# A change to a kernel

A Trainium2 kernel in raw Bass. Each change is traced through the code before it is run; then its result is given, and at the end why.

## The reference

~~~python
import numpy as np
import jax
import jax.numpy as jnp
def _softmax(x, axis=-1):
    return jax.nn.softmax(x, axis=axis)
def _gelu(x):
    return jax.nn.gelu(x, approximate=True)
def _silu(x):
    return jax.nn.silu(x)
def _sigmoid(x):
    return jax.nn.sigmoid(x)
def _layernorm(x, axis=-1, eps=1e-05):
    m = jnp.mean(x, axis=axis, keepdims=True)
    v = jnp.var(x, axis=axis, keepdims=True)
    return (x - m) / jnp.sqrt(v + eps)
def _scatter_add(tgt, idx, src, axis=0):
    return tgt.at[idx].add(src)
def _segment_sum(src, seg, n):
    return jax.ops.segment_sum(src, seg, n)
kernel_name = 'mk_rec_standalone_d1_rec_r8_6adf0b'
def setup_inputs(seed: int=0):
    np.random.seed(seed)
    _w = jnp.asarray
    def _rec_inputs():
        import jax
        import jax.numpy as jnp
        _rk = jax.random.key(seed)
        r_x = -0.000611745 + 1.00059 * jax.random.normal(jax.random.fold_in(_rk, 1), (512, 39, 64), jnp.float32)
        return r_x
    r_x = _rec_inputs()
    def _L0_rec_setup():
        import jax, jax.numpy as jnp
        import numpy as np
        B, M, D = (1024, 39, 64)
        H1, H2 = (128, 128)
        def _cin_forward(x, Ws):
            x0 = x
            h = x
            outs = []
            for W in Ws:
                h = jnp.einsum('bid,bjd,ijh->bhd', x0, h, W)
                outs.append(h)
            out = jnp.concatenate(outs, axis=1)
            return out.sum(axis=-1)
        key = jax.random.key(seed)
        kx, k0, k1 = jax.random.split(key, 3)
        x = jax.random.normal(kx, (B, M, D), dtype=jnp.float32)
        W0 = jax.random.uniform(k0, (M, M, H1), minval=-0.05, maxval=0.05, dtype=jnp.float32)
        W1 = jax.random.uniform(k1, (M, H1, H2), minval=-0.05, maxval=0.05, dtype=jnp.float32)
        return {'x': x, 'W0': W0, 'W1': W1}
    _L0_rec_all = _L0_rec_setup()
    _L0_rec_in = {k: v for k, v in _L0_rec_all.items() if k in ('W0', 'W1')}
    del _L0_rec_all
    return {'r_x': r_x, 'L0_rec_W0': _L0_rec_in['W0'], 'L0_rec_W1': _L0_rec_in['W1']}
def reference(r_x, L0_rec_W0, L0_rec_W1):
    import jax
    import jax.numpy as jnp
    def _L0_rec_ref(x, W0, W1):
        import jax, jax.numpy as jnp
        import numpy as np
        B, M, D = (1024, 39, 64)
        H1, H2 = (128, 128)
        def _cin_forward(x, Ws):
            x0 = x
            h = x
            outs = []
            for W in Ws:
                h = jnp.einsum('bid,bjd,ijh->bhd', x0, h, W)
                outs.append(h)
            out = jnp.concatenate(outs, axis=1)
            return out.sum(axis=-1)
        return _cin_forward(x, (W0, W1))
    y = _L0_rec_ref(r_x, L0_rec_W0, L0_rec_W1)
    return y
_drawn_inputs = setup_inputs
def setup_inputs(seed=0):
    import zlib
    import numpy as np
    out = dict(_drawn_inputs(seed))
    spreads = {}
    factors = {}
    for name, (base, spread) in spreads.items():
        noise = np.random.default_rng([zlib.crc32(name.encode()), seed]).standard_normal(out[name].shape)
        drawn = base * np.exp(spread * noise) if base else spread * noise
        out[name] = jnp.asarray(drawn.astype(out[name].dtype))
    for name, factor in factors.items():
        out[name] = (out[name] * factor).astype(out[name].dtype)
    return out
~~~

## The kernel

This version passes the check below.

~~~python
from contextlib import ExitStack
import concourse.bass as bass
from concourse import mybir
F32 = mybir.dt.float32
ALU = mybir.AluOpType
ONE = 20
PLACES = 40
H0 = list(range(20))
H1 = list(range(21, 40))
N0 = list(range(8))
P0 = list(range(8, 20))
P1 = list(range(21, 32))
N1 = list(range(32, 40))
ROWS = 32
ROW0 = (8, 0)
LIST = 230
SLOTS = 115
EXTRAS = 10
OWN = SLOTS - EXTRAS
X_MAIN = 9
X_N1 = 58
X_N0 = 68
X_WORDS = 78
X_PLACES = list(range(11, 20)) + list(range(40)) + list(range(21, 30)) + N1 + [32, 33] + N0 + [0, 1]
COPIES = 20
FOREIGN = list(range(EXTRAS, EXTRAS + 20))
def lists():
    first = [(i, (i - 9 + k) % 20) for i in range(20) for k in range(10)] + [(10 + i, i) for i in range(10)]
    second = [(21 + i, 21 + (i + k) % 19) for i in range(19) for k in range(10)]
    copies = [(20 + i, ONE) for i in range(COPIES)]
    near = [[[(n + i, n + (i + k) % 8) for i in range(8)] + [(n + i, n + i + 4) for i in range(k, k + 2)]
             for k in (0, 2)] for n in (0, 32)]
    first = near[1][0] + first + near[1][1]
    second = copies[:EXTRAS] + near[0][0] + near[0][1] + second + copies[EXTRAS:]
    assert len(first) == len(second) == LIST
    return first, second
def slot_pairs():
    first, second = lists()
    last = LIST - EXTRAS
    return [first[:SLOTS], second[:SLOTS], first[last:] + first[SLOTS:last], second[last:] + second[SLOTS:last]]
def v_tables():
    names = [("A0", l) for l in H0] + [("AN", l) for l in H0]
    names += [("B0", l) for l in H1] + [("BN", l) for l in H1] + [("BX", l) for l in N0]
    return {name: i for i, name in enumerate(names)}
def terms(which, pair):
    table = v_tables()
    a, b = pair
    both = [(a, b)] if a == b else [(a, b), (b, a)]
    if which and a in N0:
        return [(table["BX", l], m) for l, m in both]
    kept = P1 if which else P0
    return [(table["AB"[which] + ("0" if m in kept else "N"), l], m) for l, m in both]
V_ROWS = len(v_tables())
def piece(quarter, row, rows, slot, slots, row_step=1, slot_step=1):
    return quarter, range(row, row + rows * row_step, row_step), range(slot, slot + slots * slot_step, slot_step)
ONES = [[piece(0, ONE - 8, 1, EXTRAS, 105), piece(1, 0, 20, 1, 1)], [piece(2, ONE - 8, 1, EXTRAS, 105), piece(1, 0, 20, 2, 1)],
        [piece(3, ONE, 1, EXTRAS, 105), piece(1, 0, 20, 3, 1)], [piece(1, ONE, 1, FOREIGN[-1] + 1, 85), piece(1, 0, 20, 4, 2)],
        [piece(1, 0, 20, 6, 4)], [piece(3, 0, 20, 0, 5)], [piece(3, 0, 20, 5, 5)]]
NEAR = [[piece(0, 24, 8, 0, 8), piece(0, 25, 4, 8, 1, 2), piece(0, 24, 4, 9, 1, 2),
         piece(2, 24, 8, 0, 2, 1, 4), piece(2, 24, 8, 1, 2, 1, 4), piece(2, 25, 4, 2, 2, 2, 4), piece(2, 25, 4, 8, 1, 2),
         piece(2, 24, 4, 3, 2, 2, 4), piece(2, 24, 4, 9, 1, 2)]]
def height(pieces):
    return sum(len(rows) * len(slots) for _, rows, slots in pieces)
def near_rows(pair_of):
    seen, chunks = set(), []
    for pieces in NEAR:
        rows = []
        for quarter, some_rows, slots in pieces:
            for row in some_rows:
                for slot in slots:
                    a, b = pair_of[quarter][slot]
                    c = row + ROW0[quarter % 2]
                    product = tuple(sorted((a, b, c)))
                    rows.append(None if product in seen else product)
                    seen.add(product)
        chunks.append(rows)
    return chunks
IN_BANK = 4
TURNS = -(-OWN // IN_BANK) + 1
NEAR_TURN = 19
NEAR_STRIPS = [(0, strip, strip) for strip in range(4)]
def first_slot(k):
    return EXTRAS + IN_BANK * (k - (k > NEAR_TURN))
def own_slots(k):
    return [] if k == NEAR_TURN else range(first_slot(k), min(first_slot(k) + IN_BANK, SLOTS))
def mixed_order(pair_of):
    waiting = [[] for _ in range(4)]
    for quarter, steps in enumerate(waiting):
        for k in range(TURNS):
            if k == NEAR_TURN:
                for i, (chunk, _, strip) in enumerate(NEAR_STRIPS):
                    if strip == quarter:
                        steps += [[k, V_ROWS + len(N1) * i + n, chunk, N1[n], 1] for n in range(len(N1))]
                continue
            of = [terms(quarter % 2, pair_of[quarter][j]) for j in own_slots(k)]
            first = len(steps)
            for t in range(2):
                for place, some in enumerate(of):
                    if t >= len(some):
                        continue
                    row, m = some[t]
                    last = steps[-1] if len(steps) > first else None
                    if last and last[1] == row and last[2] + last[4] == place and last[3] + last[4] == m:
                        last[4] += 1
                    else:
                        steps.append([k, row, place, m, 1])
    free, now, order = [0] * 4, 0, []
    while any(waiting):
        behind = min(steps[0][0] for steps in waiting if steps)
        quarter = min((q for q in range(4) if waiting[q] and waiting[q][0][0] <= behind + 1),
                      key=lambda q: (max(free[q], now), -sum(step[4] for step in waiting[q])))
        k, row, place, m, count = waiting[quarter].pop(0)
        order.append((k, quarter, row, place, m, count))
        now = max(free[quarter], now)
        free[quarter] = now + count
    return order
def cin_kernel(nc: bass.Bass, x: bass.AP, u_list: bass.AP, w1: bass.AP, v_first: bass.AP, v_second: bass.AP,
               w0_ones: bass.AP, v_near: bass.AP, out: bass.AP):
    P, ALL_PAIRS, _ = x.shape
    HID = w1.shape[0]
    HALF = P // 2
    PAIRS = 32
    UNIT = 8
    GROUP = 4
    B = 2 * PAIRS
    BATCHES = ALL_PAIRS // PAIRS
    BATCH_UNITS = PAIRS // UNIT
    UNITS = ALL_PAIRS // UNIT
    GROUPS = ALL_PAIRS // GROUP
    BATCH_GROUPS = PAIRS // GROUP
    BANK = 512
    PROD_RING = 4
    X_RING = 6
    PROD = UNIT * 2 * LIST
    XU = UNIT * X_WORDS
    WORDS = 53120
    DIRECT = HID // 8
    PIECES = 8
    PIECE = HID // PIECES
    W1_LOADS = [(0, 1), (1, 2), (2, 4), (4, 8)]
    assert IN_BANK == BANK // HID
    NEAR_WORDS = len(NEAR_STRIPS) * len(N1) * ROWS
    CHUNKS = len(ONES) + len(NEAR)
    ITEMS = SLOTS - EXTRAS + CHUNKS
    ctx = ExitStack()
    with ctx:
        def sem(name):
            return ctx.enter_context(nc.semaphore(name))
        arena = ctx.enter_context(nc.sbuf_tensor("arena", [P, WORDS], F32))
        psum = ctx.enter_context(nc.psum_tensor("psum", [P, 8 * BANK], F32))
        used = [0]
        def take(words):
            at = used[0]
            used[0] += words
            assert used[0] <= WORDS
            return at
        def view(start, *dims, rows=(0, P)):
            return bass.AP(arena, rows[0] * WORDS + start, [[WORDS, rows[1] - rows[0]]] + [[s, n] for s, n in dims])
        def bank_view(start, *dims, rows=(0, P)):
            return bass.AP(psum, rows[0] * 8 * BANK + start,
                           [[8 * BANK, rows[1] - rows[0]]] + [[s, n] for s, n in dims])
        c0 = take(OWN * HID)
        s0 = [take(SLOTS * B) for _ in range(2)]
        take(EXTRAS * B)
        prod0 = take(PROD_RING * PROD)
        x0 = take(X_RING * XU)
        w0_ones0 = take(len(ONES) * HID)
        c_near0 = take(len(NEAR) * HID)
        mask0 = take(1)
        apart0 = take(2 * CHUNKS * B)
        stage0 = take(2 * HID)
        out_sb0 = take(2 * HID)
        v0 = apart0
        v_near0 = v0 + V_ROWS * ROWS
        assert v_near0 + NEAR_WORDS <= WORDS
        v_second0 = s0[0]
        w0_ones_second0 = v_second0 + V_ROWS * ROWS
        v_near_second0 = w0_ones_second0 + len(ONES) * HID
        assert v_near_second0 + NEAR_WORDS <= s0[1]
        w1_0 = s0[1] + EXTRAS * B
        u0 = w1_0 + PLACES * HID
        u_raw0 = u0 + 4 * OWN
        zeros0 = prod0
        assert u_raw0 + 8 * OWN <= prod0
        u_loaded = [sem(f"u_loaded{i}") for i in range(2)]
        zeros_ready = sem("zeros_ready")
        u_ready = sem("u_ready")
        w1_loaded = [sem(f"w1_loaded{i}") for i in range(len(W1_LOADS))]
        v_loaded = sem("v_loaded")
        v_ready = sem("v_ready")
        out1_loaded = sem("out1_loaded")
        out1_ready = sem("out1_ready")
        mask_cleared = sem("mask_cleared")
        mask_ready = sem("mask_ready")
        direct_filled = sem("direct_filled")
        direct_copied = sem("direct_copied")
        direct_moved = sem("direct_moved")
        near_loaded = sem("near_loaded")
        near_ready = sem("near_ready")
        mixed_filled = sem("mixed_filled")
        c_added = sem("c_added")
        x_loaded = [sem(f"x_loaded{i}") for i in range(X_RING)]
        prod_ready = sem("prod_ready")
        filled = sem("filled")
        emptied = sem("emptied")
        apart_moved = [sem(f"apart_moved{i}") for i in range(2)]
        near_moved = [sem(f"near_moved{i}") for i in range(2)]
        batch_done = sem("batch_done")
        staged = sem("staged")
        out_ready = sem("out_ready")
        out_stored = sem("out_stored")
        PAIR_OF = slot_pairs()
        def mixed_bank(k):
            return k if k < 8 else k % 4
        COUPLES = [4, 6, 0]
        def couple(g):
            return g % 2 if g < BATCH_GROUPS else (g - BATCH_GROUPS) % 3
        def last_user(g):
            earlier = [e for e in range(g) if couple(e) == couple(g)]
            return earlier[-1] if earlier else None
        SUMS_BEHIND = {9: 0, 14: 1, 18: 2, 23: 3}
        PRODUCTS_BEHIND = {8: 2, 13: 3, 18: 4, 23: 5}
        BY_DVE = [2, 5, 8, 11]
        def direct_by_dve(groups):
            return sum(i < groups for i in BY_DVE)
        def direct_by_act(groups):
            return groups - direct_by_dve(groups)
        def direct_part(i, odd, q):
            return (view(c0 + 8 * i + odd, (HID, OWN), (4, 2), (2, 2), rows=(HALF * q, HALF * q + HALF)),
                    bank_view(i % 4 * 2 * BANK + 2 * OWN * q, (2, OWN), (BANK, 2), (1, 2),
                              rows=(HALF * odd, HALF * odd + HALF)))
        def move_apart(engine, n, chunks, part=0, parts=1):
            i = 0
            moved_of = near_moved if chunks.start == len(ONES) else apart_moved
            for chunk, pieces in enumerate(ONES + NEAR):
                at = 0
                for quarter, rows, slots in pieces:
                    slot = slots.start + (SLOTS if quarter >= 2 and slots.start < EXTRAS else 0)
                    moved = len(rows) * len(slots)
                    if chunk in chunks:
                        if i % parts == part:
                            source = bass.AP(arena, (ROWS * quarter + rows.start) * WORDS + s0[n % 2] + slot * B,
                                             [[rows.step * WORDS, len(rows)], [slots.step * B, len(slots)], [1, B]])
                            engine.dma_start(view(apart0 + (CHUNKS * (n % 2) + chunk) * B, (1, B), rows=(at, at + moved)),
                                             source).then_inc(moved_of[n % 2], 16)
                        i += 1
                    at += moved
        block = ctx.enter_context(nc.Block())
        @block.sync
        def _(sp):
            def load_x(u):
                sp.dma_start(view(x0 + u % X_RING * XU, (X_WORDS, UNIT), (1, X_WORDS)),
                             x[:, u * UNIT:(u + 1) * UNIT, :]).then_inc(x_loaded[u % X_RING], 16)
            def load_w1(i):
                words = PLACES * PIECE
                p0, p1 = W1_LOADS[i]
                sp.dma_start(view(w1_0 + p0 * words, (words, p1 - p0), (1, words)), w1[:, p0:p1, :])\
                    .then_inc(w1_loaded[i], 16)
            load_w1(0)
            for which in range(2):
                sp.dma_start(view(u_raw0 + 4 * which * OWN, (1, 4 * OWN)), u_list[which]).then_inc(u_loaded[which], 16)
            sp.wait_ge(u_loaded[1], 16)
            for i in range(1, len(W1_LOADS)):
                load_w1(i)
            sp.wait_ge(w1_loaded[2], 16)
            sp.dma_start(view(v0, (1, V_ROWS * ROWS)), v_first).then_inc(v_loaded, 16)
            sp.dma_start(view(v_second0, (1, V_ROWS * ROWS)), v_second).then_inc(v_loaded, 16)
            sp.wait_ge(w1_loaded[-1], 16)
            for u in range(BATCH_UNITS):
                load_x(u)
            sp.dma_start(view(w0_ones0, (1, len(ONES) * HID)), w0_ones[0]).then_inc(out1_loaded, 16)
            sp.dma_start(view(w0_ones_second0, (1, len(ONES) * HID)), w0_ones[1]).then_inc(out1_loaded, 16)
            for half, at in enumerate((v_near0, v_near_second0)):
                sp.dma_start(view(at, (1, NEAR_WORDS)), v_near[half]).then_inc(near_loaded, 16)
            for u in range(BATCH_UNITS, X_RING):
                load_x(u)
            def gather(n):
                sp.wait_ge(emptied, BATCH_GROUPS * (n + 1))
                if n == 0:
                    sp.wait_ge(c_added, TURNS)
                if n >= 2:
                    sp.wait_ge(batch_done, n - 1)
                move_apart(sp, n, range(len(ONES)), 0, 2 if n == BATCHES - 1 else 1)
            def store(n):
                sp.wait_ge(out_ready, n + 1)
                sp.dma_start(out[n * B:(n + 1) * B, :], view(out_sb0, (1, 2 * HID), rows=(0, HALF)))\
                    .then_inc(out_stored, 16)
            for u in range(UNITS):
                if u + X_RING < UNITS:
                    sp.wait_ge(filled, 2 * (u + 1))
                    load_x(u + X_RING)
                n, turn = divmod(u, BATCH_UNITS)
                if turn == BATCH_UNITS - 1:
                    gather(n)
                if turn == 2 and n >= 2:
                    store(n - 2)
            for n in range(BATCHES - 2, BATCHES):
                store(n)
            sp.wait_ge(out_stored, 16 * BATCHES)
        @block.vector
        def _(dve):
            add = nc.vector.tensor_tensor
            mult = nc.vector.tensor_tensor
            nc.vector.memset(view(zeros0, (1, LIST)), 0.0).then_inc(zeros_ready, 1)
            for which in range(2):
                raw, words = u_raw0 + 4 * which * OWN, 2 * OWN
                dve.wait_ge(u_loaded[which], 16)
                add(view(u0 + which * words, (1, words)), view(raw, (1, words)), view(raw + words, (1, words)), ALU.add)\
                    .then_inc(u_ready, 1)
            def products(u):
                x, to = x0 + u % X_RING * XU, prod0 + u % PROD_RING * PROD
                dve.wait_ge(x_loaded[u % X_RING], 16 * (u // X_RING + 1))
                if u >= PROD_RING:
                    dve.wait_ge(filled, 2 * (u - PROD_RING + 1))
                T, TO = (X_WORDS, UNIT), (2 * LIST, UNIT)
                second = to + LIST
                main, half = x + X_MAIN, x + X_MAIN + 21
                ends = LIST - EXTRAS
                nc.vector.tensor_copy(view(second, TO, (ends, 2), (1, EXTRAS)),
                                      view(main + 20, T, (EXTRAS, 2), (1, EXTRAS)))
                for at, near, ends in ((to, x + X_N1, ends), (second + EXTRAS, x + X_N0, EXTRAS)):
                    mult(view(at, TO, (ends, 2), (1, 8)), view(near, T, (0, 2), (1, 8)), view(near, T, (2, 2), (1, 8)),
                         ALU.mult)
                    mult(view(at + 8, TO, (ends, 2), (1, 2)), view(near, T, (2, 2), (1, 2)),
                         view(near + 4, T, (2, 2), (1, 2)), ALU.mult)
                mult(view(to + EXTRAS, TO, (10, 20), (1, 10)), view(main, T, (1, 20), (0, 10)),
                     view(x, T, (1, 20), (1, 10)), ALU.mult)
                mult(view(to + EXTRAS + 200, TO, (1, 10)), view(main + 10, T, (1, 10)), view(main, T, (1, 10)), ALU.mult)
                mult(view(second + FOREIGN[-1] + 1, TO, (10, 19), (1, 10)), view(half, T, (1, 19), (0, 10)),
                     view(half, T, (1, 19), (1, 10)), ALU.mult).then_inc(prod_ready, 1)
            def take_out(n):
                dve.wait_ge(staged, n + 1)
                if n >= 1:
                    dve.wait_ge(out_stored, 16 * n)
                add(view(out_sb0, (1, 2 * HID), rows=(0, HALF)),
                    bank_view((2 + n % 2) * BANK, (1, 2 * HID), rows=(0, HALF)),
                    view(stage0, (1, 2 * HID), rows=(0, HALF)), ALU.add).then_inc(out_ready, 1)
            for i in BY_DVE:
                dve.wait_ge(direct_filled, i + 1)
                for odd in range(2):
                    for q in range(2):
                        to, source = direct_part(i, odd, q)
                        done = nc.vector.tensor_copy(to, source)
                done.then_inc(direct_moved, 1)
                if i == 8:
                    dve.wait_ge(v_loaded, 32)
                    v = view(v0, (1, V_ROWS * ROWS))
                    add(v, v, view(v_second0, (1, V_ROWS * ROWS)), ALU.add).then_inc(v_ready, 1)
            products(0)
            products(1)
            dve.wait_ge(out1_loaded, 32)
            w = view(w0_ones0, (1, len(ONES) * HID))
            add(w, w, view(w0_ones_second0, (1, len(ONES) * HID)), ALU.add).then_inc(out1_ready, 1)
            dve.wait_ge(near_loaded, 32)
            v = view(v_near0, (1, NEAR_WORDS))
            add(v, v, view(v_near_second0, (1, NEAR_WORDS)), ALU.add).then_inc(near_ready, 1)
            dve.wait_ge(direct_copied, direct_by_act(DIRECT))
            dve.wait_ge(direct_moved, direct_by_dve(DIRECT))
            dve.wait_ge(mask_ready, 1)
            for k in range(TURNS):
                dve.wait_ge(mixed_filled, k + 1)
                bank = mixed_bank(k) * BANK
                if k == NEAR_TURN:
                    for chunk, part, strip in NEAR_STRIPS:
                        done = nc.vector.tensor_copy(
                            view(c_near0 + chunk * HID, (1, HID), rows=(ROWS * part, ROWS * part + ROWS)),
                            bank_view(bank + chunk * HID, (1, HID), rows=(ROWS * strip, ROWS * strip + ROWS)))
                else:
                    words = len(own_slots(k)) * HID
                    c, mixed_terms = view(c0 + (first_slot(k) - EXTRAS) * HID, (1, words)), bank_view(bank, (1, words))
                    if first_slot(k) < FOREIGN[-1]:
                        done = nc.vector.scalar_tensor_tensor(c, c, view(mask0, (1, 1)), mixed_terms, ALU.mult, ALU.add)
                    else:
                        done = add(c, c, mixed_terms, ALU.add)
                done.then_inc(c_added, 1)
                if k in PRODUCTS_BEHIND:
                    products(PRODUCTS_BEHIND[k])
            for u in range(max(PRODUCTS_BEHIND.values()) + 1, UNITS):
                n, turn = divmod(u, BATCH_UNITS)
                if turn == 1 and n >= 3:
                    take_out(n - 3)
                products(u)
            for n in range(BATCHES - 3, BATCHES):
                take_out(n)
        @block.gpsimd
        def _(pool):
            for value, rows in ((1.0, (0, ROWS)), (0.0, (ROWS, HALF)), (1.0, (HALF, P))):
                done = nc.gpsimd.memset(view(mask0, (1, 1), rows=rows), value)
            done.then_inc(mask_cleared, 1)
            pool.wait_ge(mask_cleared, 1)
            nc.gpsimd.memset(view(mask0, (1, 1), rows=(ROWS, ROWS + len(N0))), 1.0).then_inc(mask_ready, 1)
            for n in range(BATCHES):
                pool.wait_ge(emptied, BATCH_GROUPS * (n + 1))
                if n == 0:
                    pool.wait_ge(c_added, TURNS)
                if n >= 2:
                    pool.wait_ge(batch_done, n - 1)
                move_apart(pool, n, range(len(ONES), CHUNKS))
        @block.scalar
        def _(act):
            for i in range(DIRECT):
                if i in BY_DVE:
                    continue
                act.wait_ge(direct_filled, i + 1)
                for odd in range(2):
                    for q in range(2):
                        to, source = direct_part(i, odd, q)
                        done = nc.scalar.copy(to, source)
                done.then_inc(direct_copied, 1)
            def stage(n):
                act.wait_ge(batch_done, n + 1)
                if n >= 1:
                    act.wait_ge(out_ready, n)
                nc.scalar.copy(view(stage0, (1, 2 * HID), rows=(0, HALF)),
                               bank_view((2 + n % 2) * BANK, (1, 2 * HID), rows=(HALF, P))).then_inc(staged, 1)
            act.wait_ge(v_ready, 1)
            act.wait_ge(out1_ready, 1)
            act.wait_ge(near_ready, 1)
            for g in range(GROUPS):
                n, in_batch = divmod(g, BATCH_GROUPS)
                at = COUPLES[couple(g)] * BANK
                if in_batch == 0 and n >= 2:
                    stage(n - 2)
                act.wait_ge(filled, g + 1)
                for odd in range(2):
                    for q in range(2):
                        done = nc.scalar.copy(
                            view(s0[n % 2] + EXTRAS * q * B + 8 * in_batch + 4 * odd, (B, SLOTS), (2, 2), (1, 2),
                                 rows=(HALF * q, HALF * q + HALF)),
                            bank_view(at + 2 * SLOTS * q, (2, SLOTS), (BANK, 2), (1, 2),
                                      rows=(HALF * odd, HALF * odd + HALF)))
                done.then_inc(emptied, 1)
            act.wait_ge(emptied, GROUPS)
            act.wait_ge(batch_done, BATCHES - 2)
            move_apart(act, BATCHES - 1, range(len(ONES)), 1, 2)
            for n in range(BATCHES - 2, BATCHES):
                stage(n)
        @block.tensor
        def _(pe):
            pe.wait_ge(zeros_ready, 1)
            for i in range(4):
                for c in range(4):
                    nc.tensor.matmul(bank_view(7 * BANK, (1, LIST), rows=(ROWS * c, ROWS * c + ROWS)),
                                     view(zeros0, (1, ROWS)), view(zeros0, (1, LIST)), start=True, stop=True)
            for i in range(DIRECT):
                if i >= 4:
                    pe.wait_ge(direct_copied, direct_by_act(i - 3))
                    if direct_by_dve(i - 3):
                        pe.wait_ge(direct_moved, direct_by_dve(i - 3))
                for k in range(8 * i, 8 * i + 8):
                    piece, at = divmod(k, PIECE)
                    for load, (p0, _) in enumerate(W1_LOADS):
                        if at == 0 and piece == p0:
                            pe.wait_ge(w1_loaded[load], 16)
                    two, odd = divmod(k % 8, 2)
                    for which in range(2):
                        c = 2 * odd + which
                        if k == 0:
                            pe.wait_ge(u_ready, which + 1)
                        done = nc.tensor.matmul(
                            bank_view((i % 4 * 2 + two // 2) * BANK + two % 2, (2, 2 * OWN),
                                      rows=(ROWS * c, ROWS * c + ROWS)),
                            view(w1_0 + piece * PLACES * PIECE + ROW0[which] * PIECE + at, (PIECE, ROWS)),
                            view(u0 + which * 2 * OWN, (1, 2 * OWN)), start=True, stop=True)
                done.then_inc(direct_filled, 1)
            def mixed_bank_free(k):
                if k < 8:
                    pe.wait_ge(direct_copied, direct_by_act(DIRECT - 4 + k // 2 + 1))
                    pe.wait_ge(direct_moved, direct_by_dve(DIRECT - 4 + k // 2 + 1))
                else:
                    pe.wait_ge(c_added, k - 8 + 1 if k < 12 else k - 4 + 1)
            def sums(g):
                u, turn = divmod(g, 2)
                before = last_user(g)
                if before is not None:
                    pe.wait_ge(emptied, before + 1)
                else:
                    pe.wait_ge(c_added, COUPLES[couple(g)] + 2 if g < BATCH_GROUPS else TURNS)
                if turn == 0:
                    pe.wait_ge(prod_ready, u + 1)
                for m in range(2):
                    for odd in range(2):
                        pair = GROUP * turn + 2 * odd + m
                        for r in range(2):
                            rows = (HALF * r, HALF * r + HALF)
                            for which in range(2):
                                c = 2 * odd + which
                                done = nc.tensor.matmul(
                                    bank_view((COUPLES[couple(g)] + r) * BANK + m, (2, LIST),
                                              rows=(ROWS * c, ROWS * c + ROWS)),
                                    view(x0 + u % X_RING * XU + pair * X_WORDS + X_MAIN + ROW0[which], (1, ROWS), rows=rows),
                                    view(prod0 + u % PROD_RING * PROD + pair * 2 * LIST + which * LIST, (1, LIST), rows=rows),
                                    start=True, stop=True)
                done.then_inc(filled, 1)
            def weigh(item):
                n, i = divmod(item, ITEMS)
                at = (2 + n % 2) * BANK
                if i == 0:
                    pe.wait_ge(emptied, BATCH_GROUPS * (n + 1))
                    if n == 0:
                        pe.wait_ge(c_added, TURNS)
                    if n >= 2:
                        pe.wait_ge(out_ready, n - 1)
                if i < SLOTS - EXTRAS:
                    j, side = EXTRAS + i, item % 2
                    nc.tensor.matmul(bank_view(at + HID, (1, HID), rows=(HALF * side, HALF * side + HALF)),
                                     view(s0[n % 2] + j * B, (1, B)), view(c0 + (j - EXTRAS) * HID, (1, HID)),
                                     start=i < 2, stop=True, skip_group_check=True)
                    return
                if i == SLOTS - EXTRAS:
                    if n == 0:
                        pe.wait_ge(out1_ready, 1)
                    pe.wait_ge(apart_moved[n % 2], 16 * sum(len(pieces) for pieces in ONES) * (n // 2 + 1))
                    pe.wait_ge(near_moved[n % 2], 16 * sum(len(pieces) for pieces in NEAR) * (n // 2 + 1))
                chunk = i - (SLOTS - EXTRAS)
                side, rows = item % 2, (0, height((ONES + NEAR)[chunk]))
                near = chunk >= len(ONES)
                w = c_near0 + (chunk - len(ONES)) * HID if near else w0_ones0 + chunk * HID
                done = nc.tensor.matmul(
                    bank_view(at + HID if near else at, (1, HID), rows=(HALF * side, HALF * side + HALF)),
                    view(apart0 + (CHUNKS * (n % 2) + chunk) * B, (1, B), rows=rows), view(w, (1, HID), rows=rows),
                    start=False, stop=True, skip_group_check=True)
                if i == ITEMS - 1:
                    done.then_inc(batch_done, 1)
            pe.wait_ge(v_ready, 1)
            order = mixed_order(PAIR_OF)
            last_step = {step[0]: i for i, step in enumerate(order)}
            banks_begun, quarters_begun = set(), set()
            for i, (k, c, row, place, m, count) in enumerate(order):
                if k not in banks_begun:
                    mixed_bank_free(k)
                    if k == NEAR_TURN:
                        pe.wait_ge(near_ready, 1)
                    banks_begun.add(k)
                done = nc.tensor.matmul(
                    bank_view(mixed_bank(k) * BANK + place * HID, (1, count * HID), rows=(ROWS * c, ROWS * c + ROWS)),
                    view(v0 + row * ROWS, (1, ROWS)),
                    view(w1_0 + m * PIECE, (PIECE, count), (PLACES * PIECE, PIECES), (1, PIECE)),
                    start=(k, c) not in quarters_begun, stop=True, skip_group_check=True)
                quarters_begun.add((k, c))
                if i == last_step[k]:
                    done.then_inc(mixed_filled, 1)
                    if k in SUMS_BEHIND:
                        sums(2 * SUMS_BEHIND[k])
                        sums(2 * SUMS_BEHIND[k] + 1)
            weighed = 0
            for g in range(BATCH_GROUPS, GROUPS):
                sums(g)
                behind = g - BATCH_GROUPS + 1
                if behind % len(COUPLES) == 0:
                    until = 2 * (ITEMS * behind // BATCH_GROUPS // 2)
                    for item in range(weighed, until):
                        weigh(item)
                    weighed = until
            for item in range(weighed, ITEMS * BATCHES):
                weigh(item)
def kernel(r_x, L0_rec_W0, L0_rec_W1):
    import numpy as _np
    import concourse.bacc as _bacc
    from concourse import mybir as _mybir
    from concourse.bass_utils import run_bass_kernel_spmd as _run
    x, w0, w1 = (_np.asarray(a) for a in (r_x, L0_rec_W0, L0_rec_W1))
    batch, fields, dim = x.shape
    hid = w0.shape[2]
    f32 = _np.float32
    def field(place):
        return place if place < ONE else place - 1
    by_row = x.reshape(batch // 4, 2, 2, fields, dim).transpose(1, 4, 0, 2, 3).reshape(2 * dim, batch // 2, fields)
    places = _np.ones((2 * dim, batch // 2, PLACES), f32)
    for p in H0 + H1:
        places[:, :, p] = by_row[:, :, field(p)]
    w1_places = _np.zeros((hid, PLACES, w1.shape[2]), f32)
    for p in H0 + H1:
        w1_places[:, p] = w1[field(p)]
    pairs = slot_pairs()
    u_list = _np.zeros((2, hid, 2, 2 * OWN), f32)
    for quarter in range(4):
        for j, (a, b) in enumerate(pairs[quarter][EXTRAS:]):
            u_list[quarter % 2, :, 0, quarter // 2 * OWN + j] = w0[field(a), field(b)]
            if a != b:
                u_list[quarter % 2, :, 1, quarter // 2 * OWN + j] = w0[field(b), field(a)]
    w0_ones = _np.zeros((2, 128, len(ONES), hid), f32)
    for i, pieces in enumerate(ONES):
        at = 0
        for quarter, rows, slots in pieces:
            for r in rows:
                for slot in slots:
                    a, b = pairs[quarter][slot]
                    b = r + ROW0[quarter % 2] if b == ONE else b
                    w0_ones[0, at, i] = w0[field(a), field(b)]
                    if a != b:
                        w0_ones[1, at, i] = w0[field(b), field(a)]
                    at += 1
    v = _np.zeros((2, hid, V_ROWS, ROWS), f32)
    for (name, l), row in v_tables().items():
        which = "AB".index(name[0])
        own, far, near, kept = (H1, H0, N0, P1) if which else (H0, H1, N1, P0)
        for r in range(ROWS):
            c = r + ROW0[which]
            if c == ONE:
                continue
            if name[1] == "X":
                full, single = c in near and (c - l) % 2 == 1, False
            elif c in far:
                full, single = True, False
            else:
                full = name[1] == "N" and c in kept and (l not in kept or c > l)
                single = name[1] == "N" and c == l
            if full or single:
                v[0, :, row, r] = w0[field(l), field(c)]
            if full:
                v[1, :, row, r] = w0[field(c), field(l)]
    near = near_rows(pairs)
    v_near = _np.zeros((2, hid, len(NEAR_STRIPS), len(N1), ROWS), f32)
    for i, (chunk, part, _) in enumerate(NEAR_STRIPS):
        for r, product in enumerate(near[chunk][ROWS * part:ROWS * part + ROWS]):
            for m in set(product or ()):
                a, b = (product[t] for t in range(3) if t != product.index(m))
                v_near[0, :, i, m - N1[0], r] = w0[field(a), field(b)]
                if a != b:
                    v_near[1, :, i, m - N1[0], r] = w0[field(b), field(a)]
    w1_pieces = w1_places.reshape(hid, PLACES, 8, -1).transpose(0, 2, 1, 3)
    laid_out = (("x", places[:, :, X_PLACES]), ("u_list", u_list.reshape(2, hid, -1)), ("w1", w1_pieces.reshape(hid, 8, -1)),
                ("v_first", v[0].reshape(hid, -1)), ("v_second", v[1].reshape(hid, -1)),
                ("w0_ones", w0_ones.reshape(2, 128, -1)), ("v_near", v_near.reshape(2, hid, -1)))
    nc = _bacc.Bacc("TRN2", target_bir_lowering=False, num_devices=1)
    arrays, args = {}, []
    for name, a in laid_out:
        a = _np.ascontiguousarray(a)
        arrays[f"in_{name}"] = a
        args.append(nc.dram_tensor(f"in_{name}", a.shape, _mybir.dt.from_np(a.dtype), kind="ExternalInput").ap())
    out_shape = (batch, w0.shape[2] + w1.shape[2])
    args.append(nc.dram_tensor("out", out_shape, _mybir.dt.float32, kind="ExternalOutput").ap())
    cin_kernel(nc, *args)
    r = _run(nc, [arrays], core_ids=[0])
    return r.results[0]["out"]
~~~

## The check

Each version is built for the chip and then run in the instruction-level simulator with its race detector on. The run must end, and the outputs must be finite and agree with the reference within bounds. A version can fail by a data race, a semaphore race, a deadlock, NaN or inf, wrong values, a read of memory that it has not written, or a refusal by the build. The simulator fills memory that was never written with NaN and refuses most reads of bytes that still belong to an earlier tile.

## Change 1, to the kernel above

~~~diff
--- before.py
+++ after.py
@@ -203,6 +203,7 @@
         prod_ready = sem("prod_ready")
         filled = sem("filled")
         emptied = sem("emptied")
+        last_emptied = sem("last_emptied")
         apart_moved = [sem(f"apart_moved{i}") for i in range(2)]
         near_moved = [sem(f"near_moved{i}") for i in range(2)]
         batch_done = sem("batch_done")
@@ -220,7 +221,7 @@
             return earlier[-1] if earlier else None
         SUMS_BEHIND = {9: 0, 14: 1, 18: 2, 23: 3}
         PRODUCTS_BEHIND = {8: 2, 13: 3, 18: 4, 23: 5}
-        BY_DVE = [2, 5, 8, 11]
+        BY_DVE = [1, 4, 6, 9, 13]
         def direct_by_dve(groups):
             return sum(i < groups for i in BY_DVE)
         def direct_by_act(groups):
@@ -229,6 +230,18 @@
             return (view(c0 + 8 * i + odd, (HID, OWN), (4, 2), (2, 2), rows=(HALF * q, HALF * q + HALF)),
                     bank_view(i % 4 * 2 * BANK + 2 * OWN * q, (2, OWN), (BANK, 2), (1, 2),
                               rows=(HALF * odd, HALF * odd + HALF)))
+        LAST_BY_DVE = [GROUPS - 5, GROUPS - 3, GROUPS - 1]
+        def sums_part(g, odd, q):
+            n, in_batch = divmod(g, BATCH_GROUPS)
+            return (view(s0[n % 2] + EXTRAS * q * B + 8 * in_batch + 4 * odd, (B, SLOTS), (2, 2), (1, 2),
+                         rows=(HALF * q, HALF * q + HALF)),
+                    bank_view(COUPLES[couple(g)] * BANK + 2 * SLOTS * q, (2, SLOTS), (BANK, 2), (1, 2),
+                              rows=(HALF * odd, HALF * odd + HALF)))
+        def wait_emptied(engine, groups):
+            by_dve = sum(g < groups for g in LAST_BY_DVE)
+            engine.wait_ge(emptied, groups - by_dve)
+            if by_dve:
+                engine.wait_ge(last_emptied, by_dve)
         def move_apart(engine, n, chunks, part=0, parts=1):
             i = 0
             moved_of = near_moved if chunks.start == len(ONES) else apart_moved
@@ -275,7 +288,7 @@
             for u in range(BATCH_UNITS, X_RING):
                 load_x(u)
             def gather(n):
-                sp.wait_ge(emptied, BATCH_GROUPS * (n + 1))
+                wait_emptied(sp, BATCH_GROUPS * (n + 1))
                 if n == 0:
                     sp.wait_ge(c_added, TURNS)
                 if n >= 2:
@@ -342,18 +355,12 @@
                         to, source = direct_part(i, odd, q)
                         done = nc.vector.tensor_copy(to, source)
                 done.then_inc(direct_moved, 1)
-                if i == 8:
+                if i == 9:
                     dve.wait_ge(v_loaded, 32)
                     v = view(v0, (1, V_ROWS * ROWS))
                     add(v, v, view(v_second0, (1, V_ROWS * ROWS)), ALU.add).then_inc(v_ready, 1)
             products(0)
             products(1)
-            dve.wait_ge(out1_loaded, 32)
-            w = view(w0_ones0, (1, len(ONES) * HID))
-            add(w, w, view(w0_ones_second0, (1, len(ONES) * HID)), ALU.add).then_inc(out1_ready, 1)
-            dve.wait_ge(near_loaded, 32)
-            v = view(v_near0, (1, NEAR_WORDS))
-            add(v, v, view(v_near_second0, (1, NEAR_WORDS)), ALU.add).then_inc(near_ready, 1)
             dve.wait_ge(direct_copied, direct_by_act(DIRECT))
             dve.wait_ge(direct_moved, direct_by_dve(DIRECT))
             dve.wait_ge(mask_ready, 1)
@@ -373,6 +380,13 @@
                     else:
                         done = add(c, c, mixed_terms, ALU.add)
                 done.then_inc(c_added, 1)
+                if k == 7:
+                    dve.wait_ge(out1_loaded, 32)
+                    w = view(w0_ones0, (1, len(ONES) * HID))
+                    add(w, w, view(w0_ones_second0, (1, len(ONES) * HID)), ALU.add).then_inc(out1_ready, 1)
+                    dve.wait_ge(near_loaded, 32)
+                    v = view(v_near0, (1, NEAR_WORDS))
+                    add(v, v, view(v_near_second0, (1, NEAR_WORDS)), ALU.add).then_inc(near_ready, 1)
                 if k in PRODUCTS_BEHIND:
                     products(PRODUCTS_BEHIND[k])
             for u in range(max(PRODUCTS_BEHIND.values()) + 1, UNITS):
@@ -380,7 +394,16 @@
                 if turn == 1 and n >= 3:
                     take_out(n - 3)
                 products(u)
-            for n in range(BATCHES - 3, BATCHES):
+            for g in LAST_BY_DVE:
+                dve.wait_ge(filled, g + 1)
+                for odd in range(2):
+                    for q in range(2):
+                        to, source = sums_part(g, odd, q)
+                        done = nc.vector.tensor_copy(to, source)
+                done.then_inc(last_emptied, 1)
+                if g == LAST_BY_DVE[0]:
+                    take_out(BATCHES - 3)
+            for n in range(BATCHES - 2, BATCHES):
                 take_out(n)
         @block.gpsimd
         def _(pool):
@@ -390,7 +413,7 @@
             pool.wait_ge(mask_cleared, 1)
             nc.gpsimd.memset(view(mask0, (1, 1), rows=(ROWS, ROWS + len(N0))), 1.0).then_inc(mask_ready, 1)
             for n in range(BATCHES):
-                pool.wait_ge(emptied, BATCH_GROUPS * (n + 1))
+                wait_emptied(pool, BATCH_GROUPS * (n + 1))
                 if n == 0:
                     pool.wait_ge(c_added, TURNS)
                 if n >= 2:
@@ -418,19 +441,17 @@
             act.wait_ge(near_ready, 1)
             for g in range(GROUPS):
                 n, in_batch = divmod(g, BATCH_GROUPS)
-                at = COUPLES[couple(g)] * BANK
                 if in_batch == 0 and n >= 2:
                     stage(n - 2)
+                if g in LAST_BY_DVE:
+                    continue
                 act.wait_ge(filled, g + 1)
                 for odd in range(2):
                     for q in range(2):
-                        done = nc.scalar.copy(
-                            view(s0[n % 2] + EXTRAS * q * B + 8 * in_batch + 4 * odd, (B, SLOTS), (2, 2), (1, 2),
-                                 rows=(HALF * q, HALF * q + HALF)),
-                            bank_view(at + 2 * SLOTS * q, (2, SLOTS), (BANK, 2), (1, 2),
-                                      rows=(HALF * odd, HALF * odd + HALF)))
+                        to, source = sums_part(g, odd, q)
+                        done = nc.scalar.copy(to, source)
                 done.then_inc(emptied, 1)
-            act.wait_ge(emptied, GROUPS)
+            wait_emptied(act, GROUPS)
             act.wait_ge(batch_done, BATCHES - 2)
             move_apart(act, BATCHES - 1, range(len(ONES)), 1, 2)
             for n in range(BATCHES - 2, BATCHES):
@@ -473,7 +494,7 @@
                 u, turn = divmod(g, 2)
                 before = last_user(g)
                 if before is not None:
-                    pe.wait_ge(emptied, before + 1)
+                    wait_emptied(pe, before + 1)
                 else:
                     pe.wait_ge(c_added, COUPLES[couple(g)] + 2 if g < BATCH_GROUPS else TURNS)
                 if turn == 0:
@@ -496,7 +517,7 @@
                 n, i = divmod(item, ITEMS)
                 at = (2 + n % 2) * BANK
                 if i == 0:
-                    pe.wait_ge(emptied, BATCH_GROUPS * (n + 1))
+                    wait_emptied(pe, BATCH_GROUPS * (n + 1))
                     if n == 0:
                         pe.wait_ge(c_added, TURNS)
                     if n >= 2:
@@ -543,12 +564,13 @@
                     if k in SUMS_BEHIND:
                         sums(2 * SUMS_BEHIND[k])
                         sums(2 * SUMS_BEHIND[k] + 1)
+            LEAD = {15: 10, 18: 10, 21: 6}
             weighed = 0
             for g in range(BATCH_GROUPS, GROUPS):
                 sums(g)
                 behind = g - BATCH_GROUPS + 1
                 if behind % len(COUPLES) == 0:
-                    until = 2 * (ITEMS * behind // BATCH_GROUPS // 2)
+                    until = 2 * ((ITEMS * behind // BATCH_GROUPS + LEAD.get(behind % (3 * BATCH_GROUPS), 0)) // 2)
                     for item in range(weighed, until):
                         weigh(item)
                     weighed = until
~~~

### Trace

1. The hunks in order.
 - A new semaphore `last_emptied`.
 - `BY_DVE` becomes [1, 4, 6, 9, 13], which alters who moves PSUM banks 0 to 7 to `c0`.
 - `LAST_BY_DVE`, `sums_part` and `wait_emptied` are new.
 - `gather` waits through `wait_emptied`.
 - The `v` add hangs on i == 9; the `w0_ones` and `v_near` adds leave the place after `products(1)`.
 - They return behind turn k == 7.
 - The DVE copies three late groups to `s0[1]`, with `take_out(5)` between.
 - Pool waits through `wait_emptied`; ACT skips those groups; PE waits in `sums` and `weigh` change.
 - `LEAD` moves weighing forward.

2. Constants. x is [128, 256, 78], so BATCHES = 8, UNITS = 32, GROUPS = 64, BATCH_GROUPS = 8, DIRECT = 16, ITEMS = 105 + 8 = 113, TURNS = 28. `LAST_BY_DVE` is [59, 61, 63], all in batch 7, which uses `s0[1]`.

3. Direct phase. Does any PE wait ask for a count that the movers cannot give? At i = 4 PE waits `direct_copied` >= 1 and nothing of the DVE: group 0 is ACT's. At i = 5, act(2) = 1 and dve(2) = 1: group 1 is the DVE's first. At i = 15, groups 0..11: act 8, dve 4. `mixed_bank_free(0)` takes 13 groups: 9 and 4. k = 2 takes 14: 9 and 5. k = 6 takes 16: 11 and 5. Each mover works in rising i, so counts name exactly the groups meant. Group i owns bank pair i % 4, so ACT on 12 (banks 0, 1) and DVE on 13 (banks 2, 3) do not collide.

4. The `v` add. i == 9 is in `BY_DVE`, so `v_ready` is still incremented. It waits `v_loaded` 32, and SP issues both loads after `w1_loaded[2]`, which depends on no engine's progress. PE reaches mixed work only after `v_ready`, while group 13's copy follows the add on the DVE without needing it. No cycle.

5. The moved adds. Who needs `out1_ready` and `near_ready` before DVE turn 7? ACT waits for both before its first sums copy. PE must therefore get through turns 0..7 without `emptied`. `mixed_bank_free(8)` wants `c_added` 1. `sums(0)` behind k = 9 wants `c_added` 6, `sums(1)` wants 8; both have no earlier user. The increment of turn 7 precedes the adds, so 8 is reached. `sums(2)` at k = 14 is the first to want `emptied` 1, and by then ACT only needs the adds, whose loads SP issues without waiting on compute. `near_ready` is needed at k == NEAR_TURN = 19, which may begin one turn early; the DVE is past 7 by then, because bank 18 % 4 and its neighbours need `c_added` of 15 and more. `products(4)` behind k = 18 wants `filled` 2, given behind PE's k = 9. This order holds.

6. Bytes under those adds. The second halves lie at `s0[0]` + 2752 up to + 4672, inside its 7360 words. ACT's first write to `s0[0]` is after `act.wait_ge(near_ready, 1)`, so their longer life is covered. `v_near0` begins 2752 words past `apart0`; gathers into `apart0` wait `c_added` TURNS. `products(0)` overwrites `zeros0`, but only after `direct_filled` 14, which the PE increments after the zero matmuls; that is later than before.

7. `emptied` counts. ACT now empties 0..58, 60, 62: 61 increments. For 64 groups, `wait_emptied` gives 61 and 3. `sums(62)`: `couple` is 54 % 3 = 0, last user 59, so 60 groups: `emptied` 59, `last_emptied` 1. Right. `sums(63)`: last user 60, 61 groups: 60 and 1, and ACT's 60th increment is group 60. Right. `sums(61)` needs 58, groups 59, no DVE part. Every call with at most 59 groups reduces to the old wait.

8. Writing `s0[1]` from the DVE. ACT's protection against batch 5's readers was `stage(5)` before g = 56, which waits `batch_done` 6. Group 59 on the DVE waits only `filled` 60. Can batch 5 still be read? `sums(59)` has last user 56, so PE waited `emptied` 57, which ACT gives after its `batch_done` 6 wait. Besides, item 677 precedes `sums(59)` in PE order, since behind = 48 gives until = 678, and MATMULs complete in program order as the Trainium skill's TensorE page states. Item 677's batch also waited the full `apart_moved` and `near_moved`, so the gathers' DMA reads are finished. The chain covers 61 and 63 too. The destination columns 8 * in_batch + 4 * odd are disjoint from ACT's.

9. PSUM banks at the end. Group 59 is on banks 4, 5; 60 on 6, 7; 61 on 0, 1; 62 on 4, 5; 63 on 6, 7. DVE on 59 runs beside ACT on 60 and PE on 61: three different couples. DVE on 61 beside ACT on 62 is 0, 1 against 4, 5. PE writes 62 only after `last_emptied` 1. Weighing and `take_out` hold banks 2 and 3. No same-bank overlap, the hazard on the Trainium skill's PSUM page. The operands are fp32 PSUM in, SBUF out, legal for VectorE, in the form that `direct_part` uses.

10. Tail order for deadlock. After `products(31)` (wants `filled` 56) the DVE waits `filled` 60. PE reaches `sums(59)` after weighing to 720 at g = 58; batch 6's first item 678 wants 56 groups emptied and `out_ready` 5, from `take_out(4)` before `products(29)`. Then `take_out(5)` wants `staged` 6, done by ACT before g = 56, and `out_stored` 80, SP's `store(4)` at u = 26. SP's `store(5)` at u = 30 wants `out_ready` 6, which follows group 59's copy; `gather(6)`, at u = 27, is already issued. PE weighs to 762 after g = 61; item 783, the first wanting `gather(6)`, comes after all sums. `sums(62)` then goes on `last_emptied` 1, and DVE groups 61 and 63 on `filled` 62 and 64. ACT then waits 61 and 3, moves its half, and `stage(6)` wants `out_ready` 6, already given. `take_out(6)` stands after all DVE copies, with nothing behind it that PE needs before `batch_done` 7. Free of a cycle.

11. `LEAD`. Behind 15: 211 + 10 = 221, until 220; batch 1 ends at 226. Item 218 now waits `gather(1)`, which needs `emptied` 16, and sums up to g = 22 are issued; SP at u = 7 wants `filled` 16 at most. Behind 18: 264; 21: 302; 24: 338; rising throughout. Behind 39: until 560, below 565; item 557 waits `gather(4)`, which needs 40 groups, `batch_done` 3 and, before it on SP, `store(2)`. That needs `take_out(2)` after `products(20)` (`filled` 34) and `stage(2)`, whose item 338 ran at behind 27. All earlier in PE order. Behind 42: 602, 45: 640, both short of item 670. The item order is unchanged, so sums and `start` flags are too.

12. Same-engine reads: the copies write `s0[1]`, which the DVE does not read after them; in-place adds have distinct, semaphore-waited inputs, all starting at partition 0, so the quadrant hang of the VectorE page does not arise.

13. Weighing. No fault was found. The riskiest new access is the DVE's write of group 59 into `s0[1]` without a `batch_done` wait; it is closed by `wait_emptied(pe, before + 1)` in `sums(59)` behind ACT's `stage(5)`. The forecast is a pass.

Verdict before the run: it passes the check (chance of passing: 94 in 100).

### Result

The version passed the check.

## Why change 1 passed

A near version failed with a data race:

~~~text
RaceCondition: Single-core race (core 0)
WRITE(arena) without proper synchronization with prior op READ(arena) that updates apart_moved0 to 16, but this WRITE only waited on apart_moved0 >= 0. The prior op is SDMA packets on HWDGE queue of SP (qSPDynamicHW) engines 0,1,2,3,4,5,6,7,8,9,10,11,12,13,14 (#22 on engine 0).
Prior Instruction I-83 :  SP DMACopy wait:S[c_added]>=28 out=[dt.float32@arena_set+48289:[[53120, 105], [1, 1], [1, 64]]] in=[dt.float32@arena_set+651520:[[53120, 1], [64, 105], [1, 64]]] queue=qSPDynamicHW mode=Copy oob_is_err=True cce_op=AluOpType.bypass single_packet=False ant_dge_precooked=False  update:S[apart_moved0]+=16
[cut]
~~~

From that version to this one:

~~~diff
--- before.py
+++ after.py
@@ -232,5 +232,4 @@
                               rows=(HALF * odd, HALF * odd + HALF)))
         LAST_BY_DVE = [GROUPS - 5, GROUPS - 3, GROUPS - 1]
-        STAGE_BEHIND = 2
         def sums_part(g, odd, q):
             n, in_batch = divmod(g, BATCH_GROUPS)
@@ -393,5 +392,5 @@
             for u in range(max(PRODUCTS_BEHIND.values()) + 1, UNITS):
                 n, turn = divmod(u, BATCH_UNITS)
-                if turn == 2 and n >= 3:
+                if turn == 1 and n >= 3:
                     take_out(n - 3)
                 products(u)
@@ -443,5 +442,5 @@
             for g in range(GROUPS):
                 n, in_batch = divmod(g, BATCH_GROUPS)
-                if in_batch == STAGE_BEHIND and n >= 2:
+                if in_batch == 0 and n >= 2:
                     stage(n - 2)
                 if g in LAST_BY_DVE:
@@ -566,4 +565,5 @@
                         sums(2 * SUMS_BEHIND[k])
                         sums(2 * SUMS_BEHIND[k] + 1)
+            LEAD = {15: 10, 18: 10, 21: 6}
             weighed = 0
             for g in range(BATCH_GROUPS, GROUPS):
@@ -571,5 +571,5 @@
                 behind = g - BATCH_GROUPS + 1
                 if behind % len(COUPLES) == 0:
-                    until = 2 * (ITEMS * behind // BATCH_GROUPS // 2)
+                    until = 2 * ((ITEMS * behind // BATCH_GROUPS + LEAD.get(behind % (3 * BATCH_GROUPS), 0)) // 2)
                     for item in range(weighed, until):
                         weigh(item)
~~~

The weakest place is reuse of `s0[n % 2]`. A batch's group copies overwrite slots that the gathers and weighing of two batches earlier read. ACT is held by `if in_batch == 0 and n >= 2:` with `stage(n - 2)`, whose `act.wait_ge(batch_done, n + 1)` comes after PE's waits on `apart_moved` and `near_moved` for that batch. The DVE's groups 59, 61 and 63 carry no such wait. They inherit it, since `sums(59)` waits for group 56, which ACT empties only after `stage(5)`.

The near version tested `in_batch == STAGE_BEHIND` with the value 2, so groups 16 and 17 were copied before `stage(0)`. The message's prior read, I-83, waits `S[c_added]>=28`, which on SP only `gather(0)` does. Its offset 651520 is row 12, slot 10 of `s0[0]`: the first `ONES` piece, 105 slots of 64 words. The write had waited on `apart_moved0 >= 0`. The print cuts off the writer; likely it is ACT's copy of group 16, whose columns begin at 0. The rule, from the message and the code, is that a write over a DMA's source must be ordered after that DMA's read, here by a wait chain from that DMA's completion semaphore. Testing `in_batch == 0` restores it before the batch's first write.

On a chip. No chip run of this version is shown, and a pass in the simulator leaves that open.

The trace in hindsight. The forecast was right. Step 8 decided it: it asked whether batch 5's readers of `s0[1]` could still be running, and followed `sums(59)` to `emptied` 57, to ACT's `stage(5)`, to `batch_done` 6 and so to the finished gathers. The near version's run broke that same line, at batch 2. Recounted: 61 ACT and 3 DVE groups; until values 220, 264, 302, 338, 560, 602, 640; `filled` 56 for `products(31)`; word offsets 2752 and 4672 within 7360 words. The run settles the doubts over deadlock in steps 5 and 10, and over the lead in step 11.

To carry over. When part of a double buffer's writes goes to another engine, or the call that carries the reuse wait moves, check that the buffer's first write of each batch, on each engine, still follows a wait reaching back to the DMA reads of two batches before.
